# A change to a kernel

A Trainium2 kernel in raw Bass. Each change is traced through the code before it is run; then its result is given, and at the end why.

## The inputs

The reference program's inputs, by name, type and shape:

~~~text
x: float32 [32, 128, 128]
cond_1024: float32 [32, 128]
L0_cond_W_z: float32 [128, 128]
L0_cond_U_z: float32 [128, 128]
L0_cond_C_z: float32 [128, 128]
L0_cond_b_z: float32 [128]
L0_cond_W_r: float32 [128, 128]
L0_cond_U_r: float32 [128, 128]
L0_cond_C_r: float32 [128, 128]
L0_cond_b_r: float32 [128]
L0_cond_W: float32 [128, 128]
L0_cond_U: float32 [128, 128]
L0_cond_C: float32 [128, 128]
L0_cond_b: float32 [128]
L0_attn_W_in: float32 [128, 648]
L0_attn_conv_w: float32 [384, 16]
L0_attn_conv_b: float32 [384]
L0_attn_dt_bias: float32 [8]
L0_attn_A_log: float32 [8]
L0_attn_D: float32 [8]
L0_attn_init_states: float32 [8, 32, 64]
L0_attn_norm_w: float32 [256]
L0_attn_W_out: float32 [256, 128]
L0_attn_W_nl: float32 [128, 128]
L0_attn_b_nl: float32 [128]
L0_cond2_WQ_w: float32 [128, 1024]
L0_cond2_WQ_b: float32 [1024]
L0_cond2_WK_w: float32 [128, 1024]
L0_cond2_WK_b: float32 [1024]
L0_cond2_WV_w: float32 [128, 1024]
L0_cond2_WV_b: float32 [1024]
L0_cond2_WO_w: float32 [1024, 128]
L0_cond2_WO_b: float32 [128]
L0_ffn_router_kernel_DE: float32 [128, 8]
L0_ffn_kernel_gating_EDF: float32 [8, 128, 256]
L0_ffn_kernel_up_EDF: float32 [8, 128, 256]
L0_ffn_kernel_down_EFD: float32 [8, 256, 128]
L1_cond_Wx: float32 [128, 512]
L1_cond_Wh: float32 [128, 512]
L1_cond_b: float32 [512]
L1_attn_wq: float32 [128, 128]
L1_attn_bq: float32 [128]
L1_attn_wk: float32 [128, 128]
L1_attn_bk: float32 [128]
L1_attn_wv: float32 [128, 128]
L1_attn_bv: float32 [128]
L1_attn_wo: float32 [128, 128]
L1_attn_bo: float32 [128]
L1_attn_rel_bias: float32 [32, 16]
L1_cond2_Wx: float32 [128, 512]
L1_cond2_Wh: float32 [128, 512]
L1_cond2_b: float32 [512]
L1_ffn_sw1: float32 [128, 256]
L1_ffn_sw2: float32 [128, 256]
L1_ffn_sw3: float32 [256, 128]
L1_ffn_ew1: float32 [8, 128, 256]
L1_ffn_ew2: float32 [8, 128, 256]
L1_ffn_ew3: float32 [8, 256, 128]
L1_ffn_rw: float32 [128, 8]
L1_ffn_rb: float32 [8]
~~~

## The kernel

This version passes the check below. Parts that the changes do not touch are left out, as marked.

~~~python
import concourse.bass as bass
from concourse import mybir
from contextlib import ExitStack
F32 = mybir.dt.float32
F32R = mybir.dt.float32r
BF16 = mybir.dt.bfloat16
ALU = mybir.AluOpType
ACT = mybir.ActivationFunctionType
AX = mybir.AxisListType
class Tok:
    def __init__(self, sem, step):
        self.sem, self.step, self.used, self.value = sem, step, False, None
class Counter:
    def __init__(self, prog, name):
        self.h = prog.ctx.enter_context(prog.nc.semaphore(name))
        self.count = 0
class Prog:
    ENG = ("tensor", "scalar", "vector", "gpsimd", "sync")
    def __init__(self, nc, ctx):
        self.nc, self.ctx = nc, ctx
        self.q = {e: [] for e in self.ENG}
    def sb(self, name, shape, dt=F32):
        return self.ctx.enter_context(self.nc.sbuf_tensor(name, shape, dt))
    def bank(self, name):
        return self.ctx.enter_context(self.nc.psum_tensor(name, [128, 512], F32))
    def counter(self, name):
        return Counter(self, name)
    def put(self, eng, counter, fn, waits, step=1):
        tok = Tok(counter, step)
        flat = []
        def take(w):
            if isinstance(w, (list, tuple)):
                for x in w:
                    take(x)
            elif w is not None:
                w.used = True
                flat.append(w)
# ... lines 38 to 42 left out
    def emit(self):
# ... lines 44 to 49 left out
        for e in self.ENG:
            def body(eng, e=e):
                seen = {}
                for fn, waits, tok in self.q[e]:
# ... lines 54 to 62 left out
                    if tok.used:
                        ins.then_inc(tok.sem.h, tok.step)
            blocks = {"tensor": block.tensor, "scalar": block.scalar, "vector": block.vector,
                            "gpsimd": block.gpsimd, "sync": block.sync}
            blocks[e](body)
class Stage:
    def __init__(self, p, name):
        self.p, self.name, self.c, self.latest = p, name, {}, {}
    def put(self, eng, fn, waits):
        if eng not in self.c:
            self.c[eng] = self.p.counter(f"s_{self.name}_{eng}")
        t = self.latest[eng] = self.p.put(eng, self.c[eng], fn, waits)
        return t
    def end(self):
        return list(self.latest.values())
    def mm(self, out, lhsT, rhs, start, stop, *waits):
        return self.put("tensor", lambda e: e.matmul(out, lhsT, rhs, start=start, stop=stop, skip_group_check=True), waits)
    def tr(self, out, in_, ident, *waits):
        return self.put("tensor", lambda e: e.transpose(out, in_, ident), waits)
    def act(self, out, in_, func, *waits, bias=0.0, scale=1.0):
        return self.put("scalar", lambda e: e.activation(out, in_, func, bias=bias, scale=scale), waits)
    def actsum(self, out, in_, func, total, *waits):
        return self.put("scalar", lambda e: e.activation(out, in_, func, accum_out=total), waits)
    def tt(self, out, a, b, op, *waits, eng="vector"):
        return self.put(eng, lambda e: e.tensor_tensor(out, a, b, op), waits)
    def ts(self, out, a, s1, s2, op0, op1, *waits, eng="vector"):
        if op1 is None:
            return self.put(eng, lambda e: e.tensor_scalar(out, a, s1, None, op0), waits)
        return self.put(eng, lambda e: e.tensor_scalar(out, a, s1, s2, op0, op1), waits)
    def stt(self, out, a, s, b, op0, op1, *waits):
        return self.put("vector", lambda e: e.scalar_tensor_tensor(out=out, in0=a, scalar=s, in1=b, op0=op0, op1=op1), waits)
    def cp(self, out, a, *waits, eng="vector"):
        return self.put(eng, lambda e: e.tensor_copy(out, a), waits)
    def red(self, out, a, op, *waits):
        return self.put("vector", lambda e: e.tensor_reduce(out, a, axis=AX.X, op=op), waits)
    def recip(self, out, a, *waits):
        return self.put("vector", lambda e: e.reciprocal(out, a), waits)
    def memset(self, out, v, *waits, eng="gpsimd"):
        return self.put(eng, lambda e: e.memset(out, v), waits)
    def sel(self, out, in_, op, fill, base, pattern, cm, *waits):
        return self.put("gpsimd", lambda e: e.affine_select(out=out, in_=in_, compare_op=op, fill=fill, base=base,
                                                            pattern=pattern, channel_multiplier=cm), waits)
def run(*lanes):
    lanes = [list(x) if isinstance(x, tuple) else [x, 1] for x in lanes]
    while lanes:
        for l in list(lanes):
            for _ in range(l[1]):
                try:
                    next(l[0])
                except StopIteration:
                    lanes.remove(l)
                    break
NB, T, D = 32, 128, 128
N = NB * T
def bc(ap, axis, n):
    a = ap.unsqueeze(axis)
    shape = list(a.shape)
    shape[axis] = n
    return a.broadcast_to(shape)
def program(nc, I, out, only=None, dbg=None):
    ctx = ExitStack()
    with ctx:
        p = Prog(nc, ctx)
        K = Kernel(p, I, out)
        K.consts()
        if only is None:
            K.all()
        else:
            K.one(only, dbg)
        p.emit()
class Kernel:
    def __init__(self, p, I, out):
        self.p, self.I, self.out = p, I, out
        sb = p.sb
        self.X = sb("X", [128, NB, T])
        self.G = sb("G", [128, NB, T])
        self.bank = [p.bank(f"B{i}") for i in range(8)]
        self.tX = None
        self.tG = None
        self.ndma = 0
        self.open = []
        self.moefree = None
        self.cattfree = None
        self.wr = None
        self.cout = p.counter('s_out')
        self.tGfree = None
        self.work = sb("work", [128, 74 * 256])
        self.catt = sb("catt", [128, 36 * 256])
        self.wfree = []
        self.NT = 6
        self.CY = 4
        self.LD = 2
        self.VC = (1, 4, 7)
        self.R1 = 8
        self.R2 = 4
        self.R3 = 14
        self.R4 = 1
        self.R5 = 1
        self.WY = 2
        self.lag2 = 1
    def area(self, base, shape, dt=F32):
        n = 1
        for s in shape[1:]:
            n *= s
        words = n if dt == F32 else (n + 1) // 2
        t, at = base
        assert at + words <= t.shape[1], (at, words, t.shape)
        base[1] = at + words
        v = t[0:shape[0], at:at + words]
        if dt != F32:
            v = v.bitcast(dt)
        if len(shape) == 3:
            v = v.rearrange("p (a b) -> p a b", b=shape[2])
        elif len(shape) == 4:
            v = v.rearrange("p (a b c) -> p a b c", b=shape[2], c=shape[3])
        return v
    def load(self, dst, src, *waits, eng="sync", counter=None):
        if counter is None:
            self.ndma += 1
            counter = self.p.counter(f"s_ld{self.ndma}")
        return self.p.put(eng, counter, lambda e: e.dma_start(dst, src), waits, 16)
    def loads(self, pairs, *waits, eng="sync"):
        self.ndma += 1
        c = self.p.counter(f"s_ld{self.ndma}")
        for d, s in pairs:
            t = self.load(d, s, *waits, eng=eng, counter=c)
        return t
    def consts(self):
        p, I = self.p, self.I
        S = self.S0 = Stage(p, "const")
        sb = p.sb
        self.ident = sb("ident", [128, 128])
        self.identb = sb("identb", [128, 128], BF16)
        t = S.memset(self.ident[:], 0.0)
        self.tI = S.sel(self.ident[:], self.ident[:], ALU.not_equal, 1.0, 0, [[-1, 128]], 1, t)
        self.tIb = S.cp(self.identb[:], self.ident[:], self.tI, eng="gpsimd")
        self.tri = sb("tri", [128, 128])
        self.triq = sb("triq", [128, 128])
        self.low = sb("low", [128, 128])
        self.ones = sb("ones", [128, 128])
        t1 = S.memset(self.ones[:], 1.0)
        t = S.sel(self.tri[:], self.ones[:], ALU.is_ge, 0.0, 0, [[1, 128]], -1, t1)
        t2 = S.sel(self.low[:], self.ones[:], ALU.is_gt, 0.0, 0, [[-1, 128]], 1, t1)
        t3 = S.ts(self.triq[:], self.tri[:], 0.25, None, ALU.mult, None, t, eng="gpsimd")
        self.tTri = t3
        self.cond = sb("condt", [32, 128])
        self.condT = sb("condT", [128, 32])
        self.condT2 = sb("condT2", [128, 32])
        tl = self.load(self.cond[:], I["cond_1024"])
        B = self.bank[0]
        t = S.tr(B[:, 0:32], self.cond[:], self.ident[0:32, 0:32], tl, self.tI)
        self.tcond = S.act(self.condT[:], B[:, 0:32], ACT.Copy, t)
        self.tcond2 = S.act(self.condT2[:], B[:, 0:32], ACT.Copy, t, scale=2.0)
        self.tcond = self.tcond2
        self.gw = sb("gw", [128, 9, 128])
        self.gb = sb("gb", [128, 3])
        ws = ["L0_cond_W_z", "L0_cond_W_r", "L0_cond_W", "L0_cond_U_z", "L0_cond_U_r", "L0_cond_U",
              "L0_cond_C_z", "L0_cond_C_r", "L0_cond_C"]
        self.lgw = self.loads([(self.gw[:, i, :], I[n]) for i, n in enumerate(ws)] +
                              [(self.gb[:, i:i + 1], I[n].rearrange("(p o) -> p o", o=1))
                               for i, n in enumerate(["L0_cond_b_z", "L0_cond_b_r", "L0_cond_b"])])
    def load_x(self):
        S, I = self.S0, self.I
        w = [self.work, 0]
        xt = self.area(w, [128, NB, D])
        tok = []
        for u in range(4):
            tok.append(self.load(xt[:, u * 8:u * 8 + 8, :], I["x"][u * 8:u * 8 + 8].rearrange("b t d -> t b d"),
                                 eng="sync" if u % 2 else "scalar"))
        cur = {}
        for u in range(8):
            B = self.bank[2 + u % 4]
            for j in range(4):
                t = S.tr(B[:, j * 128:(j + 1) * 128], xt[:, 4 * u + j, :], self.ident[:], tok[u // 2], self.tI, cur.get(u % 4))
            dst = self.X[:, 4 * u:4 * u + 4, :].rearrange("p b t -> p (b t)")
            if u % 2:
                cur[u % 4] = S.cp(dst, B[:], t)
            else:
                cur[u % 4] = S.act(dst, B[:], ACT.Copy, t)
        self.tX = list(cur.values())
        self.wfree = self.tX
    def gru(self, banks=(6, 7), zbanks=(4, 5)):
        p, I = self.p, self.I
        S = Stage(p, "gru")
        gw, gb = self.gw, self.gb
        V = p.sb("gV", [128, 3, 32])
        tw = []
        for i in (0, 1, 3, 4, 5, 6, 7):
            tw.append(S.ts(gw[:, i, :], gw[:, i, :], 0.5, None, ALU.mult, None, self.lgw))
        tw = [tw[-1], S.ts(gb[:, 0:2], gb[:, 0:2], 0.5, None, ALU.mult, None, self.lgw)]
        B = self.bank[banks[0]]
        for g in range(3):
            t = S.mm(B[:, g * 32:g * 32 + 32], gw[:, 6 + g, :], self.condT[:], True, True, tw, self.tcond)
        for g in range(3):
            tV = S.act(V[:, g, :], B[:, g * 32:g * 32 + 32], ACT.Identity, t, bias=gb[:, g:g + 1])
        h = [p.sb(f"gh{i}", [128, 32]) for i in range(2)]
        th = p.sb("gth", [128, 2, 32])
        hh = p.sb("ghh", [128, 32])
        rh = p.sb("grh", [128, 32])
        zz = p.sb("gz", [128, 32])
        aa = p.sb("ga", [128, 32])
        zh = p.sb("gzh", [128, 32])
        th_ = S.memset(h[1][:], 0.0, eng="vector")
        free = [[tV, self.wfree], self.wfree]
        def pre(q):
            BR, BZ = self.bank[banks[q % 2]], self.bank[zbanks[q % 2]]
            R3 = BR[:, 0:256].rearrange("p (s g b) -> p s g b", s=4, g=2)
            Z3 = BZ[:, 0:128].rearrange("p (s b) -> p s b", s=4)
            xq = self.X[:, :, 4 * q:4 * q + 4].rearrange("p b s -> p s b")
            S.mm(BR[:, 0:256].rearrange("p (s c) -> p s c", s=4), self.ident[:],
                 bc(V[:, 1:3, :].rearrange("p g b -> p (g b)"), 1, 4), True, False, tV, self.tI, free[q % 2])
            S.mm(Z3, self.ident[:], bc(V[:, 0, :], 1, 4), True, False)
            yield
            for out, g in ((R3[:, :, 0, :], 1), (R3[:, :, 1, :], 2), (Z3, 0)):
                S.mm(out, gw[:, g, :], xq, False, False, tw, self.tX)
                if g:
                    yield
            yield
        for _ in pre(0):
            pass
        thm = th_
        tz0 = tz_ = tcopy = tzh = None
        gcopy = [None, None]
        for t in range(T):
            if t % 4 == 0 and t + 4 < T:
                ahead = pre(t // 4 + 1)
            q = (t // 4) % 2
            B, BZ = self.bank[banks[q]], self.bank[zbanks[q]]
            o, oz = (t % 4) * 64, (t % 4) * 32
            hp, hn = h[(t + 1) % 2][:], h[t % 2][:]
            m = self.mmh(S, B, o, gw[:, 4, :], hp, thm)
            mz = self.mmh(S, BZ, oz, gw[:, 3, :], hp)
            a1 = S.act(th[:, 1, :], B[:, o:o + 32], ACT.Tanh, m, thm)
            a0 = S.act(th[:, 0, :], BZ[:, oz:oz + 32], ACT.Tanh, mz, thm)
            trh = S.stt(rh[:], th[:, 1, :], 1.0, hp, ALU.add, ALU.mult, a1, thm)
            m = self.mmh(S, B, o + 32, gw[:, 5, :], rh[:], trh)
            if t + 4 < T or t % 4:
                next(ahead, None)
            a2 = S.act(hh[:], B[:, o + 32:o + 64], ACT.Tanh, m, tzh)
            tz_ = S.ts(zz[:], th[:, 0, :], 0.5, 0.5, ALU.mult, ALU.add, a0)
            t1 = S.tt(aa[:], zz[:], hp, ALU.mult, tz_)
            t1 = S.tt(aa[:], hp, aa[:], ALU.subtract, t1)
            tzh = S.tt(zh[:], zz[:], hh[:], ALU.mult, a2)
            thm = S.tt(hn, zh[:], aa[:], ALU.add, tzh, t1, gcopy[t % 2])
            free[q] = a2
            gcopy[t % 2] = S.cp(self.G[:, :, t], hn, thm, self.tGfree, eng="gpsimd")
            yield
        self.tG = gcopy
    def lstm(self, li, banks=(6, 7), obanks=(4, 5)):
        p, I = self.p, self.I
        S = Stage(p, f"lstm{li}")
        pre_ = "L1_cond" if li == 0 else "L1_cond2"
        if not hasattr(self, "lt"):
            self.lt = dict(lw=p.sb("lw", [128, 8, 128]), b3=p.sb("lb3", [128, 128], BF16), b4=p.sb("lb4", [4, 128]),
                           r4=p.sb("lr4", [4, 128]), q4=p.sb("lq4", [4, 128], BF16),
                           ind=p.sb("lind", [128, 4, 4, 32], BF16), H=[p.sb(f"lH{i}", [128, 32]) for i in range(2)],
                           Dc=p.sb("lD", [128, 32]), th=p.sb("lth", [128, 4, 32]), tc=p.sb("ltc", [128, 32]),
                           pp=p.sb("lp", [128, 32]), qq=p.sb("lq", [128, 32]))
            self.lfree = None
        lt, lfree = self.lt, self.lfree
        lw, b3, b4, r4, q4, ind, H = lt["lw"], lt["b3"], lt["b4"], lt["r4"], lt["q4"], lt["ind"], lt["H"]
        Dc, th, tc, pp, qq = lt["Dc"], lt["th"], lt["tc"], lt["pp"], lt["qq"]
        ld = self.loads([(lw[:, 0:4, :], I[pre_ + "_Wx"].rearrange("k (g e) -> k g e", g=4)),
                         (lw[:, 4:8, :], I[pre_ + "_Wh"].rearrange("k (g e) -> k g e", g=4)),
                         (b4[:, :], I[pre_ + "_b"].rearrange("(g e) -> g e", g=4))], lfree)
        tw = [S.ts(lw[:, 0:3, :], lw[:, 0:3, :], 0.5, None, ALU.mult, None, ld, eng="gpsimd"),
              S.ts(lw[:, 4:7, :], lw[:, 4:7, :], 0.25, None, ALU.mult, None, ld, eng="gpsimd"),
              S.ts(lw[:, 7, :], lw[:, 7, :], 0.5, None, ALU.mult, None, ld, eng="gpsimd")]
        t = S.ts(b4[:], b4[:], self.half3(S), None, ALU.mult, None, ld, self.thalf)
        z = S.memset(b3[:], 0.0, lfree)
        t1 = S.cp(b3[0:4, :], b4[:], t, z)
        t2 = S.tt(r4[:], b4[:], b3[0:4, :], ALU.subtract, t1)
        t3 = S.cp(b3[32:36, :], r4[:], t2)
        t4 = S.cp(q4[:], r4[:], t2)
        t5 = S.tt(r4[:], r4[:], q4[:], ALU.subtract, t4, t3)
        t6 = S.cp(b3[64:68, :], r4[:], t5)
        z = S.memset(ind[:], 0.0, lfree)
        for base in (0, 32, 64):
            v = ind[base:base + 4]
            z = S.sel(v, v, ALU.not_equal, 1.0, 0, [[0, 4], [-1, 4], [0, 32]], 1, z)
        tb = [t3, t6, z]
        tD = S.memset(Dc[:], 0.0, z)
        free = [self.wfree, self.wfree]
        def pre(q):
            BF, BO = self.bank[banks[q % 2]], self.bank[obanks[q % 2]]
            F3 = BF[:, 0:384].rearrange("p (s g b) -> p s g b", s=4, g=3)
            O3 = BO[:, 0:128].rearrange("p (s b) -> p s b", s=4)
            xq = self.X[:, :, 4 * q:4 * q + 4].rearrange("p b s -> p s b")
            S.mm(F3[:, :, 0:2, :], b3[0:68, :], ind[0:68, :, 0:2, :], True, False, tb, free[q % 2])
            S.mm(F3[:, :, 2, :], b3[0:68, :], ind[0:68, :, 3, :], False, False)
            S.mm(O3, b3[0:68, :], ind[0:68, :, 2, :], True, False)
            for out, g in ((F3[:, :, 0, :], 0), (F3[:, :, 1, :], 1), (F3[:, :, 2, :], 3), (O3, 2)):
                S.mm(out, lw[:, g, :], xq, False, False, tw, self.tX)
                yield
        yield
        for _ in pre(0):
            pass
        thm = S.cp(H[1][:], self.condT2[:], lfree, self.tcond2)
        ttc = None
        gcopy = [None, None]
        for t in range(T):
# ... lines 364 to 366 left out
            B, BO = self.bank[banks[q]], self.bank[obanks[q]]
            o, oo = (t % 4) * 96, (t % 4) * 32
            hp, hn = H[(t + 1) % 2][:], H[t % 2][:]
            for i, g in enumerate((0, 1, 3)):
                m = self.mmh(S, B, o + 32 * i, lw[:, 4 + g, :], hp, thm)
            mo = self.mmh(S, BO, oo, lw[:, 6, :], hp)
            if t + 4 < T or t % 4:
                next(ahead, None)
            a1 = S.act(th[:, 0:3, :].rearrange("p g b -> p (g b)"), B[:, o:o + 96], ACT.Tanh, m, thm)
            ao = S.act(th[:, 3, :], BO[:, oo:oo + 32], ACT.Tanh, mo, thm)
            t1 = S.stt(pp[:], th[:, 0, :], 1.0, th[:, 2, :], ALU.add, ALU.mult, a1)
            t2 = S.stt(qq[:], th[:, 1, :], 1.0, Dc[:], ALU.add, ALU.mult, tD, a1)
            tD = S.stt(Dc[:], qq[:], 0.5, pp[:], ALU.mult, ALU.add, t1, t2, ttc)
            ttc = S.act(tc[:], Dc[:], ACT.Tanh, tD, thm, scale=0.5)
            thm = S.stt(hn, th[:, 3, :], 1.0, tc[:], ALU.add, ALU.mult, ttc, ao, gcopy[t % 2])
            free[q] = [a1, ao]
            gcopy[t % 2] = S.cp(self.G[:, :, t], hn, thm, self.tGfree, eng="gpsimd")
            yield
        self.tG = gcopy
        self.lfree = S.end()
    def mmh(self, S, B, o, w, h, *waits):
        for j in range(0, 128, 32):
            t = S.mm(B[j:j + 32, o:o + 32], w[:, j:j + 32], h, False, True, *waits)
        return t
    def half3(self, S):
        if not hasattr(self, "h3"):
            self.h3 = self.p.sb("h3", [4, 1])
            t = self.S0.memset(self.h3[:], 0.5)
            self.thalf = self.S0.sel(self.h3[:], self.h3[:], ALU.not_equal, 1.0, -3, [[0, 1]], 1, t)
        return self.h3[:]
    def mamba_prep(self):
        p, I = self.p, self.I
        sb = p.sb
        S = Stage(p, "mprep")
# ... lines 401 to 413 left out
        pairs = [(self.win[:], I["L0_attn_W_in"]),
# ... lines 415 to 417 left out
                 (self.cw[:], I["L0_attn_conv_w"].rearrange("(c p) k -> p c k", p=128)),
                 (self.dtb[:], bc(I["L0_attn_dt_bias"], 0, 128)),
                 (self.alog[:], bc(I["L0_attn_A_log"], 0, 128)),
                 (self.h0[:], I["L0_attn_init_states"].rearrange("(c h) q n -> (h q) c n", c=2))]
        for c in range(2):
            pairs.append((self.nw[:, c:c + 1], I["L0_attn_norm_w"][c * 128:c * 128 + 128].rearrange("(p o) -> p o", o=1)))
            for j in range(4):
                pairs.append((self.dcol[32 * j:32 * j + 32, c:c + 1],
                              bc(I["L0_attn_D"][4 * c + j:4 * c + j + 1], 0, 32)))
        for c in range(3):
            pairs.append((self.cb[:, c:c + 1], I["L0_attn_conv_b"][c * 128:c * 128 + 128].rearrange("(p o) -> p o", o=1)))
# ... lines 429 to 432 left out
        for c in range(2):
            t = S.ts(self.dg[:, c, :], self.ident[:], self.dcol[:, c:c + 1], None, ALU.mult, None, t, self.tI)
        self.tap = self.area([self.work, 74 * 256 - 3 * self.NT * 128], [128, 3 * self.NT, 128])
        for c in range(3):
            for k in range(self.NT):
                tg = S.ts(self.tap[:, c * self.NT + k, :], self.ident[:], self.cw[:, c, k:k + 1], None, ALU.mult, None,
                          ld, self.tI)
        t = [t, tg]
        B = self.bank[1]
        for c in range(2):
            tm = S.tr(B[0:64, c * 128:c * 128 + 128], self.h0[:, c, :], self.ident[:], ld, self.tI)
        t2 = S.act(self.h0T[:], B[0:64, 0:256], ACT.Copy, tm, scale=0.5)
        t3 = S.act(self.alog[:], self.alog[:], ACT.Exp, ld)
# ... lines 446 to 448 left out
    def mamba_dt(self, bs=range(NB)):
        p = self.p
        S = Stage(p, "mdt")
        n0, n = bs[0], len(bs)
        if not hasattr(self, "adt"):
            c = [self.catt, 6144]
            self.adt, self.dth, self.ec, self.q1, self.q2, self.q3 = (self.area(c, [128, NB, 8]) for _ in range(6))
        B = self.bank[0]
        s = slice(n0, n0 + n)
        P = B[:, 0:8 * n].rearrange("p (b h) -> p b h", h=8)
        for i, b in enumerate(bs):
            tm = S.mm(P[:, i, :], self.G[:, b, :], self.win[:, 640:648], True, True, self.tG, self.tmw)
        x, e, z, q = self.dth[:, s, :], self.q1[:, s, :], self.q2[:, s, :], self.q3[:, s, :]
        t = S.tt(x, P, bc(self.dtb[:], 1, n), ALU.add, tm)
        t = S.stt(e, x, -1.0, x, ALU.mult, ALU.min, t)
        t = S.act(e, e, ACT.Exp, t)
# ... lines 465 to 479 left out
        yield
        t = S.tt(a, x, bc(self.alog[:], 1, n), ALU.mult, t)
        t = S.ts(a, a, 2.0, None, ALU.mult, None, t)
        P2 = B[:, 256:256 + 8 * n].rearrange("p (b h) -> p b h", h=8)
# ... lines 484 to 486 left out
        self.tdt = [t, t2]
    def mamba(self, bs=range(NB), workers=2):
        self.tdt = None
        w = [self.work, 0]
        units = [list(bs)[i:i + 4] for i in range(0, len(bs), 4)]
        self.cvb = [self.area(w, [128, 3, 512]) for _ in range(3)]
        self.c0b = [self.area(w, [128, 512]) for _ in range(3)]
        self.cvready, self.cvfree = {}, {}
        gens = [self.mamba_conv(units, w), (self.mamba_dt(bs), 2)]
        gens += [self.mamba_worker(k, units, w) for k in range(workers)]
        self.done = []
        return gens
    def mamba_conv(self, units, w):
        S = Stage(self.p, "mconv")
        self.open.append(S)
        ar = lambda *s, dt=F32: self.area(w, list(s), dt)
        XP = [ar(128, 4, 144) for _ in range(3)]
        th = [ar(128, 512) for _ in range(2)]
        NT = self.NT
        BI, BT = self.bank[6], self.bank[7]
# ... lines 507 to 510 left out
        pend = None
        for u, un in enumerate(units):
            while u >= 3 and u - 3 not in self.cvfree:
                yield
            Gu = self.G[:, un[0]:un[0] + 4, :].rearrange("p b t -> p (b t)")
# ... lines 516 to 518 left out
            for c in range(3):
                X, th_ = XP[n % 3], th[n % 2]
                t = S.mm(BI[:], self.win[:, 256 + c * 128:384 + c * 128], Gu, True, True, fI, self.tG, self.tmw)
                fI = tx = S.act(X[:, :, 16:144], BI[:].rearrange("p (b t) -> p b t", b=4), ACT.Copy, t, fX[n % 3])
                yield
                for k in range(NT):
                    t = S.mm(BT[:], self.tap[:, c * NT + k, :], X[:, :, 1 + k:129 + k], k == 0, k == NT - 1, tx, fT)
                acc = cv[:, c, :].rearrange("p (b t) -> p b t", b=4)
                fT = t = S.act(cv[:, c, :], BT[:], ACT.Identity, t, fcv, bias=self.cb[:, c:c + 1])
# ... lines 528 to 530 left out
                th2 = [t, t]
                for k in range(NT, 16):
                    for i in range(2):
                        b2 = slice(2 * i, 2 * i + 2)
                        th2[i] = S.stt(acc[:, b2, :], X[:, b2, 1 + k:129 + k], self.cw[:, c, k:k + 1], acc[:, b2, :],
                                       ALU.mult, ALU.add, th2[i])
                    if (k - NT) % self.CY == self.CY - 1:
                        yield
                t = th2
                fX[n % 3] = t
                def silu(t=t, c=c, th_=th_, n=n, cv=cv, C0=C0, u=u, tks=tks, fcv=fcv):
                    ta = S.act(th_, cv[:, c, :], ACT.Tanh, t, fth[n % 2], scale=0.5)
                    if c < 2:
                        t1 = S.stt(cv[:, c, :], th_, 1.0, cv[:, c, :], ALU.add, ALU.mult, ta)
                    else:
                        t1 = S.stt(C0[0:64, :], th_[64:128, :], 1.0, cv[64:128, c, :], ALU.add, ALU.mult, ta, fcv)
                        t1 = S.stt(cv[0:64, c, :], th_[0:64, :], 1.0, cv[0:64, c, :], ALU.add, ALU.mult, ta)
                    fth[n % 2] = t1
                    tks.append(t1)
                    if c == 2:
                        self.cvready[u] = tks
# ... lines 552 to 556 left out
    def mamba_worker(self, wk, units, w):
        p = self.p
        S = Stage(p, f"mamba{wk}")
        self.open.append(S)
        ar = lambda *s, dt=F32: self.area(w, list(s), dt)
        B0, B1, B2 = self.bank[3 * wk:3 * wk + 3]
        wc = [self.catt, wk * 3072]
        E = [self.area(wc, [128, 8, 128]) for _ in range(2)]
# ... lines 565 to 580 left out
        def decay(n):
            b, k = seq[n], n % 2
            e, z = E[k], zt[k]
            ef = e.rearrange("p h t -> p (h t)")
            t = S.tt(e, bc(self.tri[:], 1, 8), bc(self.adt[:, b, :], 2, 128), ALU.mult, self.tdt, fE[k], eng="gpsimd")
            yield
            t1 = S.mm(B1[:], self.low[:], ef[:, 0:512], True, True, t, fb[1])
# ... lines 588 to 592 left out
            t = S.mm(B1[:, 0:256], self.G[:, b, :], self.win[:, 0:256], True, True, fb[1])
            t = S.act(z, B1[:, 0:256], ACT.Tanh, t, fz[k], scale=0.5)
            fb[1] = tz = S.stt(z, z, 1.0, B1[:, 0:256], ALU.add, ALU.mult, t)
            ahead[n] = [e1, e2, tz]
# ... lines 597 to 600 left out
        for u in range(wk, len(units), 2):
            un = units[u]
            while u not in self.cvready:
                yield
            tth = [self.cvready[u], self.wfree]
            cv, C0 = self.cvb[u % 3], self.c0b[u % 3]
            ub = slice(un[0], un[0] + 4)
            Gu = self.G[:, ub, :].rearrange("p b t -> p (b t)")
            for j, b in enumerate(un):
                ts_ = slice(j * 128, j * 128 + 128)
                n += 1
                nxt = decay(n + 1) if n + 1 < len(seq) else iter(())
                e, k = E[n % 2], n % 2
                e1, e2, tz = ahead.pop(n)
                S.mm(B2[:, 256:384], cv[0:64, 2, ts_], C0[0:64, ts_], True, True, tth, fb[2])
                for c in range(2):
                    t = S.tr(B2[:, c * 128:c * 128 + 128], cv[:, c, ts_], self.ident[:], tth, self.tI)
                tcbm = S.tt(cbm[:], B2[:, 256:384], self.triq[:], ALU.mult, t, tE, self.tTri)
                txd = S.tt(xdt[:].rearrange("p (h q) -> p h q", h=8), B2[:, 0:256].rearrange("p (h q) -> p h q", h=8),
                           bc(self.dth[:, b, :], 2, 32), ALU.mult, t, tY)
                fb[2] = [tcbm, txd]
                next(nxt, None)
                tE = S.tt(e, e, bc(cbm[:], 1, 8), ALU.mult, e1, e2, tcbm, eng="gpsimd")
                yield
                next(nxt, None)
                yield
                for c in range(2):
                    S.mm(B0[:, c * 128:c * 128 + 128], cv[:, c, ts_], self.dg[:, c, :], c == 0, False, fb[0])
                S.mm(B0[:, 256:512], C0[0:64, ts_], self.h0T[:], False, False)
                yield
                next(nxt, None)
                for h in range(8):
                    for r in range(0, 128, 32):
                        t = S.mm(B0[r:r + 32, h * 32:h * 32 + 32], e[:, h, r:r + 32], xdt[:, h * 32:h * 32 + 32],
                                 False, True, tE, txd)
                fE[k] = tY = t
                y = y4[:, j, :]
                y3 = y.rearrange("p (h q) -> p h q", h=8)
                t = S.tt(y3, B0[:, 256:512].rearrange("p (h q) -> p h q", h=8), bc(self.ec[:, b, :], 2, 32), ALU.mult,
                         t, self.tdt, t_yT)
                t = S.tt(y, y, B0[:, 0:256], ALU.add, t)
# ... lines 642 to 653 left out
            for h in range(2):
                for j in (2 * h, 2 * h + 1):
                    for c in range(2):
                        t = S.tr(B2[:, (j % 2) * 256 + c * 128:(j % 2) * 256 + c * 128 + 128], y4[:, j, c * 128:c * 128 + 128],
                                 self.ident[:], trs, fb[2])
                t_yT = t
                fb[2] = S.act(yT[:, :, h * 256:h * 256 + 256].rearrange("p c (j t) -> p j c t", j=2),
# ... lines 661 to 678 left out
            Xu = self.X[:, ub, :].rearrange("p b t -> p (b t)")
            t3 = S.stt(Xu, B1[:], self.bnl[:], Xu, ALU.add, ALU.add, t2, self.tX)
            fb[1] = t3
            t4 = S.tt(Xu, Xu, Gu, ALU.add, t3, eng="gpsimd")
            self.done.append(t4)
            yield
    def cond2_prep(self, banks=(0, 1)):
        p, I = self.p, self.I
        S = Stage(p, "cprep")
# ... lines 688 to 694 left out
        self.avo = ar(16, NB, 128)
        self.a0 = [ar(16, 512) for _ in range(2)]
        w = [self.work, 54 * 256]
        WV = self.area(w, [128, 8, 128])
# ... lines 699 to 707 left out
        W = lambda n: I[n].rearrange("k (c m) -> k c m", c=8)
# ... lines 709 to 717 left out
        z2 = S.memset(avb, 0.0, self.wfree)
        t = S.sel(self.blk[:], self.ones[:, 0:2], ALU.is_ge, 0.0, 0, [[-64, 2]], 1, self.tI, self.tIb, self.tTri)
        self.tblk = S.sel(self.blk[:], self.blk[:], ALU.is_ge, 0.0, 63, [[64, 2]], -1, t)
        t = S.memset(self.selc[:], 0.0)
        for part in range(3):
            t = S.sel(self.selc[:], self.selc[:], ALU.not_equal, 1.0, -16 * part, [[-1, 16], [0, 64]], 1, t)
        self.tsel = t
        B0, B1 = self.bank[banks[0]], self.bank[banks[1]]
        for c in range(8):
            S.mm(B0[:, c * 32:c * 32 + 32], self.WK[:, c, :], self.condT[:], True, True, ld, self.tcond, self.wfree)
# ... lines 728 to 735 left out
        for g in range(2):
            for i in range(4):
                t = S.tr(B1[:, i * 128:i * 128 + 128], self.WQ[:, 4 * g + i, :], self.ident[:], ld, self.tI, f1, self.wfree)
            f1 = S.act(wqT[:, 4 * g:4 * g + 4, :].rearrange("p c m -> p (c m)"), B1[:], ACT.Copy, t)
        tb = S.cp(bqb, bc(self.ckc[:, 0, :], 2, 128), ld)
        for c in range(8):
            t = S.mm(B0[:, c * 64:c * 64 + 64], wqT[:, c, :], akb[:, c].rearrange("p i b -> p (i b)"), True, True, f0, f1)
# ... lines 743 to 762 left out
        self.tb0, self.tb1 = f
    def cond2(self, bs=range(NB), workers=2):
        w = [self.work, 0]
        units = [list(bs)[i:i + 4] for i in range(0, len(bs), 4)]
        self.done = []
        return [self.cond2_worker(k, units[k::workers], w) for k in range(workers)]
    def cond2_worker(self, wk, units, w):
        S = Stage(self.p, f"cond2{wk}")
        free = self.wfree if wk else self.wlow
        self.open.append(S)
        ar = lambda *s, dt=F32: self.area(w, list(s), dt)
        Bs = self.bank[3 * wk + 2]
        ring = [self.bank[i] for i in (3 * wk, 3 * wk + 1, 6 + wk)]
        KP = ar(128, 8, 4, 130)
        pr = [ar(128, 512) for i in range(5)]
# ... lines 778 to 780 left out
        R = ar(128, 64, 4)
        A = ar(128, 4 * 3, 48, dt=BF16)
        AT = ar(48, 3, 512, dt=BF16)
        a0 = self.a0[wk]
        att = [ar(128, 512) for i in range(2)]
        tpad = S.memset(KP[:, :, :, 0:1], 0.0, free)
        tpad = S.memset(KP[:, :, :, 129:130], 0.0, free, tpad)
        fs = [self.tb0, self.tb1, self.tcw, free]
        fr = [fs] * 3
        r_ = 0
        fKP = [free] * 8
        fpr = [free] * 5
        x = 0
        tex = tA = tAT = ta0 = None
# ... lines 795 to 797 left out
        for un in units:
            ub = slice(un[0], un[0] + 4)
            Xu = self.X[:, ub, :].rearrange("p b t -> p (b t)")
            S3 = Bs[:, 0:256].rearrange("p (b h j) -> p b h j", b=4, h=16)
            for i, b in enumerate(un):
                for r in range(0, 128, 32):
                    t = S.mm(S3[r:r + 32, i, :, 0], self.X[:, b, r:r + 32], self.Gak[:, b, :], i == 0, False,
                             fs, self.tcw, self.tX)
            for c in range(8):
                iq, ik = r_ % 3, (r_ + 1) % 3
                r_ += 2
                Bq, Bk = ring[iq], ring[ik]
                tk = S.mm(Bk[:], self.WK[:, c, :], Xu, True, True, fr[ik], self.tcw, self.tX)
                tq = S.mm(Bq[:], self.WQ[:, c, :], Xu, True, True, fr[iq])
                fr[ik] = tk = S.act(KP[:, c, :, 1:129], Bk[:].rearrange("p (b t) -> p b t", b=4), ACT.Identity, tk, fKP[c],
# ... lines 813 to 822 left out
                for j in range(3):
                    for i in range(4):
                        for r in range(0, 128, 32):
                            ts = S.mm(S3[r:r + 32, i, 2 * c:2 * c + 2, j + 1],
                                      pr[xs[j]][:, i * 128 + r:i * 128 + r + 32], self.blk[:], False, False,
                                      tp[j], self.tblk)
                    fpr[xs[j]] = ts
# ... lines 830 to 834 left out
            t = S.red(m, sc, ALU.max, t)
            t = S.tt(sc, sc, bc(m, 2, 4), ALU.subtract, t)
            t = S.act(sc, sc, ACT.Exp, t, scale=0.125)
            t = S.red(sm, sc, ALU.add, t)
            t = S.recip(sm, sm, t)
            t = S.tt(sc, sc, bc(sm, 2, 4), ALU.mult, t)
            Av = A.rearrange("p (b j) (q h) -> p b j q h", b=4, q=3)
            Sv = sc.rearrange("p (b h) j -> p b j h", b=4)
            Rb = R.rearrange("p x y -> p (x y)").rearrange("p (b j h) -> p b j h", b=4, j=4)
            A3, S3_, R3 = (lambda k: Av[:, :, :, k, :]), Sv[:, :, 1:4, :], Rb[:, :, 1:4, :]
            ta = S.cp(A3(0), S3_, t, tAT)
            tb = S.tt(R3, S3_, A3(0), ALU.subtract, ta)
            ta = S.cp(A3(1), R3, tb)
            tb = S.tt(R3, R3, A3(1), ALU.subtract, ta)
            tA = S.cp(A3(2), R3, tb)
            yield
            yield
            for i in range(4):
                t1 = S.tr(Bs[0:16, i * 128:i * 128 + 128], Sv[:, i, 0, :], self.ident[:], t, self.tI)
            ta0 = S.act(a0, Bs[0:16, :], ACT.Copy, t1, ta0)
            fs = ta0
            tAT_r = []
# ... lines 857 to 865 left out
            yield
            for i, b in enumerate(un):
                to = S.mm(Bs[:, i * 128:i * 128 + 128], self.avo[:, b, :], a0[:, i * 128:i * 128 + 128], i == 0, False,
                          ta0, fs, self.tavo)
            tex = to
            late = []
            def wo(c, av, t):
                def go():
                    nonlocal to
                    fatt[c % 2] = to = S.mm(Bs[:], self.WO[:, c, :], av, False, c == 7, t)
                return go
            for c in range(8):
# ... lines 878 to 899 left out
                fpr[xs[0]] = fpr[xs[1]] = t3
                t3 = S.tt(av, av, u2, ALU.add, t3, prods[2], eng="vector" if c in self.VC else "gpsimd")
                fpr[xs[2]] = t3
                late.append(wo(c, av, t3))
# ... lines 904 to 911 left out
    def moe_load(self, li):
        I, E = self.I, 8 + li
# ... lines 914 to 918 left out
        self.trw = self.loads([(self.rw[:], I[("L0_ffn_router_kernel_DE", "L1_ffn_rw")[li]])] +
                              ([(self.rb[:], bc(I["L1_ffn_rb"], 0, 128))] if li else []))
        self.twe = []
        for e in range(E):
            g, u, d = (I[ng][e], I[nu][e], I[nd][e]) if e < 8 else (I["L1_ffn_sw1"], I["L1_ffn_sw2"], I["L1_ffn_sw3"])
            self.twe.append(self.loads([(self.wraw[:, e, 0:256], g), (self.wraw[:, e, 256:512], u),
                                        (self.wraw[:, e, 512:768].rearrange("p (c d) -> p c d", c=2),
                                         d.rearrange("(c f) d -> f c d", c=2))],
                                       self.moefree, eng=("sync", "scalar")[e % 2] if li == 0 else "sync"))
    def moe_route(self, li, bs, bank, w):
        p = self.p
        S = Stage(p, f"route{li}")
# ... lines 931 to 943 left out
        m1, m2, q1, q2 = (ar(128, n) for _ in range(4))
        Wp = ar(128, n, 24, dt=BF16)
        WT = ar(24, n * 128, dt=BF16)
        B = self.bank[bank]
        P = B[:, 0:8 * n].rearrange("p (b e) -> p b e", e=8)
# ... lines 949 to 994 left out
        return WT
    def moe(self, li, bs=range(NB)):
        self.moe_load(li)
        self.done = []
        return [self.moe_lane(li, bs)]
    def moe_lane(self, li, bs):
        w = [self.work, 0]
        ar = lambda *s, dt=F32: self.area(w, list(s), dt)
        WT = self.moe_route(li, bs, 5, w)
        yield
        S = Stage(self.p, f"moe{li}")
# ... lines 1006 to 1008 left out
        NH = 4
        hh = [ar(128, 512) for _ in range(NH)]
# ... lines 1011 to 1017 left out
        bank = self.bank
        BG, BU, BO, BW = bank[0:2], bank[2:4], bank[4:6], bank[6:8]
# ... lines 1020 to 1026 left out
        E = 8 + li
# ... lines 1028 to 1030 left out
        def mm3(out, a, b, start, stop, *waits):
            S.mm(out, a[0], b[0], start, False, *waits)
            S.mm(out, a[0], b[1], False, False)
            return S.mm(out, a[1], b[0], False, stop)
        def split(n):
            d, x = wr[n % 2], self.wraw[:, n % E, :]
            t = S.act(d[0][:], x, ACT.Copy, self.twe[n % E], fwr[n % 2])
            return [t, S.tt(d[1][:], x, d[0][:].bitcast(F32), ALU.subtract, t)]
        late = []
        def down(e, fc, q, k, th, un, n):
# ... lines 1041 to 1043 left out
            B = BO[q]
# ... lines 1045 to 1061 left out
        def part(e, fc, q, m, t3, un, n):
            def go():
                t4 = S.act(hr[m][0][:], hh[m], ACT.Copy, t3, fhr[m])
                fh[m] = t5 = S.tt(hr[m][1][:], hh[m], hr[m][0][:].bitcast(F32), ALU.subtract, t4, eng="gpsimd")
                late.append((e, fc, q, m, [t4, t5], un, n))
            return go
# ... lines 1068 to 1070 left out
        for gi, grp in enumerate(groups):
# ... lines 1072 to 1075 left out
            for e in range(E):
                a = wr[n % 2]
                twn = tw
                for q, un in enumerate(grp):
                    b = [x[:] for x in gr[q]]
                    u = 2 * gi + q
                    if e < 8:
                        W_ = BW[q]
                        tW = S.mm(W_[:], self.selw[:, e, :], WT[:, u * 512:u * 512 + 512], True, True, self.tWT,
                                  self.tselw, fW[q])
                    for fc in range(2):
                        i, m = k % 2, k % NH
                        G_, U_ = BG[i], BU[i]
# ... lines 1089 to 1120 left out
    def attn_prep(self, bank=0, waits=None):
        p, I = self.p, self.I
        S = Stage(p, "aprep")
# ... lines 1124 to 1143 left out
        B = self.bank[bank]
        for i in range(4):
            t = S.tr(B[:, i * 128:i * 128 + 128], raw[:, i, :], self.ident[:], ld, self.tI, waits, self.tcond)
        for i in range(4):
            f = S.act(self.awT[i], B[:, i * 128:i * 128 + 128], ACT.Copy, t)
# ... lines 1149 to 1183 left out
    def attn(self, bs=range(NB), workers=2):
        w = [self.work, 0]
        self.scr = [[self.p.nc.dram_tensor(f"scr{k}{i}", [128, 3, 256], BF16, kind="Internal").ap() for i in range(2)]
                    for k in range(workers)]
        units = [list(bs)[i:i + 2] for i in range(0, len(bs), 2)]
        self.done = []
        return [self.attn_worker(k, units[k::workers], w) for k in range(workers)]
    def attn_worker(self, wk, units, w):
        S = Stage(self.p, f"attn{wk}")
        self.open.append(S)
        ar = lambda *s, dt=F32: self.area(w, list(s), dt)
        banks = self.bank[3 * wk:3 * wk + 3]
# ... lines 1196 to 1200 left out
        Q = ar(51, 16, 256, dt=BF16)
        Kt = ar(51, 16, 256, dt=BF16)
        V = ar(128, 2 * 16, 96)
# ... lines 1204 to 1207 left out
        P = [self.aP[2 * wk + i] for i in range(2)]
# ... lines 1209 to 1218 left out
        def pv(i, g, k, te):
            def go():
# ... lines 1221 to 1226 left out
                if g == 3:
                    tpv = t
                    O = B2[:, 0:144].rearrange("p (h d) -> p h d", h=16)
# ... lines 1230 to 1234 left out
        def transpose(i, t):
            nonlocal to
            to = t1 = S.tr(B2[:, 256:384], o, self.ident[:], t)
            f[2] = S.act(oT[:, i * 128:i * 128 + 128], B2[:, 256:384], ACT.Copy, t1, toT)
# ... lines 1239 to 1344 left out
        def go(gens):
            run(*gens)
            e = [s.end() for s in self.open]
            self.open = []
            return e
# ... lines 1350 to 1370 left out
        t1 = self.load(self.X[:], self.I["dX"])
# ... lines 1372 to 1390 left out
def host_consts():
    import numpy as np
    oh = np.zeros((32, 512), np.float32)
    for j in range(255):
        oh[bucket(j - 127), j] = 1.0
        oh[bucket(j - 127), 256 + 254 - j] = 1.0
    return {"onehot": oh}
def bucket(n):
    import numpy as np
    if n < 16:
        return max(n, 0)
    v = np.log(np.float32(n) / np.float32(16)).astype(np.float32) / np.float32(np.log(128 / 16)) * np.float32(16)
    return min(16 + int(v), 31)
_INS = ['x', 'cond_1024', 'L0_cond_W_z', 'L0_cond_U_z', 'L0_cond_C_z', 'L0_cond_b_z', 'L0_cond_W_r', 'L0_cond_U_r',
# ... lines 1405 to 1412 left out
def kernel(**inputs):
# ... lines 1414 to 1421 left out
    for name, v in data.items():
        a = _np.ascontiguousarray(v)
        arrays[f"in_{name}"] = a
        args[name] = nc.dram_tensor(f"in_{name}", a.shape, _mybir.dt.from_np(a.dtype), kind="ExternalInput").ap()
    out = nc.dram_tensor("out_0", (NB, T, D), F32, kind="ExternalOutput").ap()
# ... lines 1427 to 1430 left out
~~~

## The check

Each version is built for the chip and then run in the instruction-level simulator with its race detector on. The run must end, and the outputs must be finite and agree with the reference within bounds. A version can fail by a data race, a semaphore race, a deadlock, NaN or inf, wrong values, a read of memory that it has not written, or a refusal by the build. The simulator fills memory that was never written with NaN and refuses most reads of bytes that still belong to an earlier tile.

## Change 1, to the kernel above

~~~diff
--- before.py
+++ after.py
@@ -149,7 +149,7 @@
         self.work = sb("work", [128, 74 * 256])
         self.catt = sb("catt", [128, 36 * 256])
         self.wfree = []
-        self.NT = 6
+        self.NT = 5
         self.CY = 4
         self.LD = 2
         self.VC = (1, 4, 7)
@@ -277,11 +277,13 @@
                 S.mm(out, gw[:, g, :], xq, False, False, tw, self.tX)
                 if g:
                     yield
-            yield
+            tpre[q % 2] = S.latest["tensor"]
+            yield
+        tpre = [None, None]
         for _ in pre(0):
             pass
         thm = th_
-        tz0 = tz_ = tcopy = tzh = None
+        tz_ = tzh = maa = mzh = None
         gcopy = [None, None]
         for t in range(T):
             if t % 4 == 0 and t + 4 < T:
@@ -290,9 +292,12 @@
             B, BZ = self.bank[banks[q]], self.bank[zbanks[q]]
             o, oz = (t % 4) * 64, (t % 4) * 32
             hp, hn = h[(t + 1) % 2][:], h[t % 2][:]
-            m = self.mmh(S, B, o, gw[:, 4, :], hp, thm)
-            mz = self.mmh(S, BZ, oz, gw[:, 3, :], hp)
-            a1 = S.act(th[:, 1, :], B[:, o:o + 32], ACT.Tanh, m, thm)
+            if t:
+                m = self.mmh(S, B, o, gw[:, 4, :], zh[:], tzh)
+                mz = mzh = self.mmh(S, BZ, oz, gw[:, 3, :], zh[:])
+            else:
+                m = mz = None
+            a1 = S.act(th[:, 1, :], B[:, o:o + 32], ACT.Tanh, m, thm, tpre[q] if not t % 4 else None)
             a0 = S.act(th[:, 0, :], BZ[:, oz:oz + 32], ACT.Tanh, mz, thm)
             trh = S.stt(rh[:], th[:, 1, :], 1.0, hp, ALU.add, ALU.mult, a1, thm)
             m = self.mmh(S, B, o + 32, gw[:, 5, :], rh[:], trh)
@@ -300,9 +305,13 @@
                 next(ahead, None)
             a2 = S.act(hh[:], B[:, o + 32:o + 64], ACT.Tanh, m, tzh)
             tz_ = S.ts(zz[:], th[:, 0, :], 0.5, 0.5, ALU.mult, ALU.add, a0)
-            t1 = S.tt(aa[:], zz[:], hp, ALU.mult, tz_)
+            t1 = S.tt(aa[:], zz[:], hp, ALU.mult, tz_, maa)
             t1 = S.tt(aa[:], hp, aa[:], ALU.subtract, t1)
-            tzh = S.tt(zh[:], zz[:], hh[:], ALU.mult, a2)
+            tzh = S.tt(zh[:], zz[:], hh[:], ALU.mult, a2, mzh)
+            if t + 1 < T:
+                q1, s1 = ((t + 1) // 4) % 2, (t + 1) % 4
+                self.mmh(S, self.bank[banks[q1]], s1 * 64, gw[:, 4, :], aa[:], t1)
+                maa = self.mmh(S, self.bank[zbanks[q1]], s1 * 32, gw[:, 3, :], aa[:])
             thm = S.tt(hn, zh[:], aa[:], ALU.add, tzh, t1, gcopy[t % 2])
             free[q] = a2
             gcopy[t % 2] = S.cp(self.G[:, :, t], hn, thm, self.tGfree, eng="gpsimd")
~~~

### Trace

1. The hunks in order.
 - `self.NT = 5`: number of conv taps done on the tensor engine, hence the size of `self.tap` at the top of `work` and the range of the vector-engine tap loop.
 - `pre`: records `tpre[q % 2]` (newest tensor token) before its final yield, and `tpre` is created before `pre(0)` runs.
 - Initial names: `maa`, `mzh` added, `tz0`, `tcopy` dropped.
 - Step start: for `t > 0` the recurrent matmuls take `zh` instead of `hp`. For `t = 0` none is issued. `a1` gains a wait on `tpre[q]` when `t % 4 == 0`.
 - Step end: `aa` and `zh` writes gain waits on `maa` and `mzh`. New matmuls of `aa` go into step t+1's slots of `bank[banks[q1]]` and `bank[zbanks[q1]]`.

2. NT. `self.tap` is `[128, 15, 128]` at word 74*256 − 1920, so it ends exactly at the end of `work` and starts 384 words higher than before. Its writer loops `range(self.NT)` and its reader uses `c * NT + k`, so both give 0..14. Tensor taps k = 0..4 use `stop` at k = 4. Vector taps run k = 5..15, reading `X[:, b2, 1 + k:129 + k]`, at most 16:144 of 144. With `CY = 4` the yields fall at k−5 = 3 and 7, two of them; ten taps formerly also gave two. All 16 taps remain covered.

3. Algebra. `aa = hp − zz*hp`, `zh = zz*hh`, `hn = zh + aa`. The product of U with h becomes U·zh + U·aa, two fp32 accumulations with `start=False`. At `t = 0`, `h[1]` is zero, so omitting the product is right. The first `aa` is 0 − zz*0 = 0, finite.

4. Is the target slot initialised before the `aa` matmul crosses a block? `pre` yields after the V matmuls, after g=1, after g=2, and after g=0 with `tpre` set. At t = 0, 1, 2, 3, `next(ahead, None)` advances it once each, before the `aa` matmuls of that step. At t = 3, q1 = (4//4)%2 = 1 and s1 = 0, and the last `pre(1)` matmul is already in the tensor queue. The Trainium skill says matmuls start and complete in program order, so the `start=True` clear precedes the accumulation. At t = 123 block 31 is likewise finished. At t = 124 no generator is made, at t = 125 the old one merely ends, and at t = 127 `if t + 1 < T` stops the new matmuls. This closes.

5. First trip, t = 0: `m = mz = None`. `a1` waits `thm` and `tpre[0]`, the token of the last `pre(0)` matmul into BZ. `a0` follows on the same strict FIFO queue, behind that wait. Both banks are written by then. For t = 4, `m` is a later tensor token than `tpre[1]`, so that wait adds nothing.

6. Are `aa` and `zh` overwritten while the tensor engine reads them? `tt(aa, zz, hp, ..., tz_, maa)` waits for the last `aa` matmul, and the U_r one precedes it in order. `tzh` waits `mzh`, the later of the two `zh` groups. The write before each read is covered by `t1` and by `tzh`. `trh` still needs `hp`, and `a1` waits `thm`. SBUF closes.

7. PSUM banks, a middle trip t = 1: B = bank 6, o = 64, BZ = bank 4, q1 = 0, s1 = 2. The chain on bank 6 is: the `zh` matmul writes columns 64:96; `a1` reads them; the `rh` matmul writes 96:128 after `trh`; `a2 = S.act(hh[:], B[:, o + 32:o + 64], ACT.Tanh, m, tzh)` reads 96:128. The new line `self.mmh(S, self.bank[banks[q1]], s1 * 64, gw[:, 4, :], aa[:], t1)` writes 128:160 of bank 6 over all four quadrants.

8. Is that write ordered after `a2`? It waits `t1`, the subtract. That follows the `aa` multiply, which waits `tz_` and `maa`. `tz_` waits `a0`, issued on ScalarE before `a2`. The vector queue in front of it holds `trh` and `zz`; `tzh`, the first operation waiting on `a2`, is issued after `t1`. So no path from `a2` reaches the new matmul. In the other direction `a2` waits only the `rh` matmul's `m` and the previous step's `tzh`, not the new matmul. The two are unordered.

9. Do they overlap in practice? After `trh`, the tensor engine runs four short `rh` matmuls plus one `pre` portion, while VectorE runs three small operations to `t1`. `a2` starts once `m` completes, and the `aa` matmul starts when `t1` does, so the two land close together. The columns are disjoint, but the Trainium skill's PSUM page says a TensorE write and a ScalarE read of one bank and quadrant at once collide, disjoint columns included, with wrong data read.

10. Before the change, the next write into B was the `hp` matmul waiting `thm`, which follows `tzh`, which waits `a2`. The hunk moves half of that product ahead of `a2` and loses this order. The separate `zbanks` keep `a0`'s read apart from the `rh` matmul in just this way.

11. Remaining places. The second new matmul writes BZ, whose reader `a0` is behind `t1`: closed. At t = 3 the new write goes to bank 7 while `a2` reads bank 6: closed. The `zh` matmul waits `tzh`, after `a2`: closed. The `mz` matmuls write BZ while `a1` reads B, different banks. No wait cycle appears, as every new wait names an already queued instruction.

12. Weighing: values, slots and SBUF order hold. The one fault is the `aa` matmul into bank 6 or 7 unordered with `a2`'s read of that bank, in every step with t % 4 below 3. The forecast is a PSUM bank conflict reported as a race; the remaining doubt is whether the detector works by bank or by bytes.

Verdict before the run: it fails with a data race (chance of passing: 24 in 100).

### Result

The version failed with a data race.

~~~text
PsumBankConflict: PSUM bank conflict (core 0): PE WRITE(B6) and the earlier Activation READ(B6) both use PSUM bank 6, partitions 0-31, and nothing orders them: the earlier instruction is Activation instruction #37 and engine PE is only synchronized with Activation instructions through #36.
Prior Instruction I-20869 : ACT Activation wait:S[s_gru_tensor]>=3 out=[dt.float32@ghh_set:[[32, 128], [1, 32]]] in=[dt.float32@B6_set+32:[[512, 128], [1, 32]], 0, 1, 0] func=ActivationFunctionType.Tanh  update:S[s_gru_scalar]++1
Current Instruction I-118 :  PE Matmult wait:S[s_gru_vector]>=7 out=[dt.float32@B6_set+64:[[512, 32], [1, 32]]] in=[dt.float32@ga_set:[[32, 128], [1, 32]], dt.float32@gw_set+512:[[1152, 128], [1, 32]]] start_tensor_calc=False stop_tensor_calc=True tile_size=(128, 32) tile_position=(0, 0) 
~~~

## Trying a fix

Step 8 found this. The message's PE write to B6+64 from ga and gw+512 is the U_r product of aa for step 1; Activation #37 is a2 of step 0, reading B6+32. PE knows only #36, a0. The first aa matmul must also wait for a2.

~~~diff
--- before.py
+++ after.py
@@ -311,5 +311,5 @@
             if t + 1 < T:
                 q1, s1 = ((t + 1) // 4) % 2, (t + 1) % 4
-                self.mmh(S, self.bank[banks[q1]], s1 * 64, gw[:, 4, :], aa[:], t1)
+                self.mmh(S, self.bank[banks[q1]], s1 * 64, gw[:, 4, :], aa[:], t1, a2)
                 maa = self.mmh(S, self.bank[zbanks[q1]], s1 * 32, gw[:, 3, :], aa[:])
             thm = S.tt(hn, zh[:], aa[:], ALU.add, tzh, t1, gcopy[t % 2])
~~~

The wait on a2 puts the bank 6 or 7 write after the read in every step, and the BZ write follows in the tensor queue. No cycle arises: a2 needs only the earlier rh matmul and the previous tzh. No space or slot changes. The remaining risk is a fault hidden later, in the left-out lines that the five taps touch or in rounding of the split product; both look small. Chance of passing: 88 in 100.

The patched version passed the check.

The pass confirms that ordering the `aa` product behind `a2` removes the reported conflict, and that no further fault shows under this check; the patched version was not run on a chip. It is a cure. It gives up the overlap of both `aa` matmul groups with `a2`. The U_z group, queued behind the wait, and steps with t % 4 = 3 did not need it. Issuing the U_z group first, with the wait on `t1`, and the U_r group second, with the wait on `a2`, would let the U_z group still overlap `a2`. That form was not run.

## Why change 1 failed

The deciding rule, in the message, is by bank and quadrant: a TensorE write and a ScalarE read there that nothing orders conflict, even at disjoint columns; the Trainium skill's PSUM page says that the two at once collide. The page gives an error status and mostly wrong read data, so a run on a chip can go wrong; whether the two overlap in time is not run. Before the change, the next write into that bank waited `thm`, which follows `tzh` and so `a2`.

The trace in hindsight. The forecast was right, and step 8 decided it. Step 7 traced t = 1, columns 128:160; the message shows the same pair already at t = 0, columns 64:96, which step 12's range of t covers. The counts agree: `s_gru_tensor>=3` is the V product, `tpre[0]` and the `rh` product; `s_gru_vector>=7` is two scalings, the memset, `trh`, `zz` and two `aa` operations. Step 12's open doubt is settled: for two engines in PSUM, as here, the detector works by bank and partitions, not bytes. The pass of the patched version bears out steps 2 to 6 as far as this check reaches. Step 9's timing is an estimate, not run.

To carry over. When a matmul is issued earlier to shorten a recurrence, list every ScalarE or VectorE read or write still pending in its PSUM bank and quadrants, whatever the columns, and check that a chain of waits and queue order puts the matmul after each one.
